# A change to a kernel

A Trainium2 kernel in raw Bass. Each change is traced through the code before it is run; then its result is given, and at the end why.

## The inputs

From the reference program:

~~~python
kernel_name = 'mk_decoder_postln_d1_seqx_r4_54f300'
~~~

The reference program's inputs, by name, type and shape:

~~~text
x: float32 [1, 2048, 256]
ctx_1024: float32 [1, 1601, 256]
L0_attn_wq: float32 [256, 256]
L0_attn_bq: float32 [256]
L0_attn_wk: float32 [256, 256]
L0_attn_bk: float32 [256]
L0_attn_wv: float32 [256, 256]
L0_attn_bv: float32 [256]
L0_attn_wo: float32 [256, 256]
L0_attn_bo: float32 [256]
L0_xattn_learnable_matrix: float32 [256, 256]
L0_ffn_shared_w1: float32 [1024, 256]
L0_ffn_shared_w2: float32 [256, 1024]
L0_ffn_experts_w1: float32 [8, 1024, 256]
L0_ffn_experts_w2: float32 [8, 256, 1024]
L0_ffn_gate_w: float32 [8, 256]
~~~

## The kernel

This version passes the check below. Parts that the changes do not touch are left out, as marked.

~~~python
import numpy as np
import concourse.bass as bass
from concourse import mybir
from contextlib import ExitStack
S = 2048
D = 256
H = 16
DH = D // H
CTX = 1601
HID = 1024
NE = 8
P = 128
DC = D // P
NT = S // P
QB = 512
NQ = S // QB
TPQ = QB // P
# ... lines 18 to 22 left out
WE = 2 * DC * HID
WU = NX * WE // H
TB = 2
TW = TB * P
# ... lines 27 to 29 left out
COLUMNS = 2 * S // P
NCOL = COLUMNS + NE
NEG = -1.0e30
WSCALE = 256.0
# ... lines 34 to 44 left out
    whole, share = [], {1: [], 2: []}
# ... lines 46 to 53 left out
        per = TPQ // quarters
# ... lines 55 to 59 left out
VW = 32
# ... lines 61 to 106 left out
        rows = group_rows(group, MROW)
        mm = nc.tensor.matmul(bank[:, at:at + w], qstack[rows, slot, t * P:(t + 1) * P],
                              kstack[rows, slot, c:c + w], start=True, stop=not diagonal)
# ... lines 110 to 120 left out
    step = places[1] - places[0] if len(places) > 1 else 1
# ... lines 122 to 139 left out
def decoder_layer(nc, x, xT, ctx_n, ctxT, wq, wk, wv, wo, b_qk, bv, bo, lm, w_all, gT, out):
    f32, f16, bf16, u32 = mybir.dt.float32, mybir.dt.float16, mybir.dt.bfloat16, mybir.dt.uint32
    ALU = mybir.AluOpType
    ACT = mybir.ActivationFunctionType
    X = mybir.AxisListType.X
# ... lines 145 to 151 stand in the diff
        def keep(name, shape, dt):
            return whole.enter_context(nc.sbuf_tensor(name, shape, dt))
        res = keep("res", [P, NT, D], f32)
# ... lines 155 to 161 stand in the diff
            attn = two.enter_context(nc.sbuf_tensor("attn", [P, NT, DH + D], f32))
            with ExitStack() as three:
                bo_rows = three.enter_context(nc.sbuf_tensor("bo_rows", [P, D], f32))
                values = three.enter_context(nc.sbuf_tensor("values", [P, H, NT, VW], f32))
                qstack = three.enter_context(nc.sbuf_tensor("qstack", [P, NSTACK, S], f16))
                kstack = three.enter_context(nc.sbuf_tensor("kstack", [P, NSTACK, S], f16))
                ident16 = three.enter_context(nc.sbuf_tensor("ident16", [P, 2, P], bf16))
                hide_keys = three.enter_context(nc.sbuf_tensor("hide_keys", [P, 2, P], bf16))
# ... lines 170 to 186 left out
            weights = two.enter_context(nc.sbuf_tensor("weights", [P, 2, NX * WE], f16))
            finish(nc, f32, f16, u32, ALU, ACT, X, res, attn, mats, wo_split, xm, gate_split, ident32, eps_col, w_split_d,
                   weights, rows_d, by_token, out)
def project(nc, f32, f16, ALU, ACT, x, xT, ctx_n, ctxT, wq, wk, wv, wo, b_qk, bv, bo, lm, gT,
# ... lines 191 to 194 left out
    with es:
        def sb(name, shape, dt):
            return es.enter_context(nc.sbuf_tensor(name, shape, dt))
        def sem(name):
            return es.enter_context(nc.semaphore(name))
# ... lines 200 to 204 left out
        g_in = sb("g_in", [P, DC, NE], f32)
# ... lines 206 to 216 left out
        xT_in = [sem(f"xT_in{q}") for q in range(NQ)]
# ... lines 218 to 222 left out
        pool_zeroed, pool_done, stacks_set = sem("pool_zeroed"), sem("pool_done"), sem("stacks_set")
        swapped, queries_swapped = sem("swapped"), sem("queries_swapped")
        qk_w_hi, qk_w_lo, x_hi, x_lo, vo_hi, vo_lo = sem("qk_w_hi"), sem("qk_w_lo"), sem("x_hi"), sem("x_lo"), sem("vo_hi"), sem("vo_lo")
# ... lines 226 to 228 left out
        NG = 4 * NQ
# ... lines 230 to 269 left out
        def _(act):
# ... lines 271 to 273 left out
            def first_half_x(q):
                cols = slice(q * QB, (q + 1) * QB)
                act.wait_ge(xT_in[q], 16)
                nc.scalar.activation(x_split[:, 0, :, cols], xT_sb[:, :, cols], ACT.Copy).then_inc(x_hi, 1)
            first_half_x(0)
            act.wait_ge(qk_bias_in, 16)
            for g in range(NG):
# ... lines 281 to 289 left out
                if g == OTHERS:
                    act.wait_ge(vo_w_in, 16 * 2)
# ... lines 292 to 299 stand in the diff
                nc.scalar.activation(values[:, :, t, 0:DH], vt_ps[t % 2][:, 0:D].rearrange("p (h d) -> p h d", d=DH),
                                     ACT.Copy).then_inc(v_copied, 1)
# ... lines 302 to 308 left out
        def _(pool):
# ... lines 310 to 315 left out
            nc.gpsimd.memset(values[:, :, :, DH:VW], 0.0).then_inc(pool_zeroed, 1)
            nc.gpsimd.memset(ident16[:, 0], 0.0).then_inc(pool_zeroed, 1)
# ... lines 318 to 325 stand in the diff
                                    base=0, pattern=[[-1, P]], channel_multiplier=1).then_inc(pool_done, 1)
# ... lines 327 to 357 left out
        def _(dve):
            def second_half_x(q):
                cols = slice(q * QB, (q + 1) * QB)
                dve.wait_ge(x_hi, q + 1)
                nc.vector.tensor_tensor(x_split[:, 1, :, cols], xT_sb[:, :, cols], x_split[:, 0, :, cols], ALU.subtract).then_inc(x_lo, 1)
# ... lines 363 to 383 left out
            for g in range(NG):
# ... lines 385 to 394 left out
                nc.vector.scalar_tensor_tensor(out=qk16[:, c, what, 1, cols], in0=qk_ps[g % 3][:], scalar=b_cols[:, what, c:c + 1],
                                               in1=qk16[:, c, what, 0, cols], op0=ALU.add, op1=ALU.subtract).then_inc(qk_lo, 1)
                take_pieces(pieces_behind("qk", g))
# ... lines 398 to 404 stand in the diff
                take_pieces(pieces_behind("m", n))
# ... lines 406 to 486 left out
        def sem(name):
            return es.enter_context(nc.semaphore(name))
# ... lines 489 to 495 left out
        ring = [es.enter_context(nc.psum_tensor(f"ring{i}", [P, QB], f32)) for i in range(NRING)]
# ... lines 497 to 684 left out
            def normalise(bank, h):
                turned = bank[:].rearrange("p (t b v) -> p t b v", t=TPQ, b=NQ)
                tiles = attn[:].rearrange("p (b t) d -> p t b d", t=TPQ)
                nc.vector.reciprocal(inv[:, h % 2], turned[:, :, :, DH:DH + 1]).then_inc(inv_ready, 1)
                dve.wait_ge(inv_ready, h + 1)
                nc.vector.tensor_tensor(tiles[:, :, :, (h + 1) * DH:(h + 2) * DH], turned[:, :, :, 0:DH],
                                        inv[:, h % 2].broadcast_to([P, TPQ, NQ, DH]), ALU.mult).then_inc(ring_done, 1)
# ... lines 692 to 711 left out
def finish(nc, f32, f16, u32, ALU, ACT, X, res, attn, mats, wo_split, xm, gate_split, ident32, eps_col, w_split_d,
           weights, rows_d, by_token, out):
    es = ExitStack()
    with es:
        def sb(name, shape, dt):
            return es.enter_context(nc.sbuf_tensor(name, shape, dt))
# ... lines 718 to 723 stand in the diff
        NALL = F0 + NC - HEAD
        LONE = F0 - 1 if HALVES % TB else None
# ... lines 726 to 732 stand in the diff
        work = sb("work", [P, 2 * 2 * DC * QB], f32)
        yT32 = work[:, 0:2 * DC * QB].rearrange("p (i c n) -> p i c n", i=2, c=DC)
        yT = [yT32[:, i].rearrange("p c n -> p (c n)").bitcast(f16).rearrange("p (s c n) -> p s c n", s=2, c=DC)
# ... lines 736 to 743 left out
        def region(first, *shape):
            names = "abcd"[:len(shape)]
            return heads[:, first:first + int(np.prod(shape))].rearrange(
# ... lines 747 to 753 stand in the diff
        key = region(at + NT * NE, NT, NE)
        hot = region(at + 2 * NT * NE, 2, NT, NE)
# ... lines 756 to 758 left out
        place = region(YR + NT * NE, NT, NE)
# ... lines 760 to 773 left out
        before = sb("before", [P, P], f32)
# ... lines 775 to 785 left out
        gates = sb("gates", [P, 2, NT], f32)
# ... lines 787 to 797 left out
        detour = sb("detour", [P, NCOL], f32)
# ... lines 799 to 805 stand in the diff
        f_mean_var = sb("f_mean_var", [P, NT, 2], f32)
# ... lines 807 to 809 left out
# ... lines 810 to 823 stand in the diff
        ones_zero, consts_ready = sem("ones_zero"), sem("consts_ready")
        chosen_step, count_step, counts_ready, place_step = sem("chosen_step"), sem("count_step"), sem("counts_ready"), sem("place_step")
        in_column_step, sort_ready, sort_read, index_step = sem("in_column_step"), sem("sort_ready"), sem("sort_read"), sem("index_step")
        tokens_ready, weights_known, dests_ready = sem("tokens_ready"), sem("weights_known"), sem("dests_ready")
# ... lines 828 to 834 stand in the diff
        f_stats_done, f_aggr_done, f_sd_done, f_rstd_done, f_shift_done = (
# ... lines 836 to 847 stand in the diff
            return n if n < R0 else n - F0 + HEAD
        def half_step(n):
            return isinstance(n, int) and H0 <= n < F0
        def groups(n):
            return 1 if isinstance(n, int) and n == LONE else TB
        def y_count(n, i):
            return n * TB + (i + 1) - (1 if isinstance(n, int) and LONE is not None and n > LONE else 0)
        def first_column(n):
            return (n - R0) * TB if not half_step(n) else COLUMNS + (n - H0) * TB
        def in_turn(engine, step, first, last):
# ... lines 858 to 860 left out
            with engine.Fori(0, pairs) as k:
                for j in range(2):
# ... lines 863 to 880 stand in the diff
                if c >= NG:
                    sp.wait_ge(combined, TB * (c - NG + 1))
                for r in range(2):
                    sp.dma_start(returned[:, c % NG, r],
                                 by_token[r * S + c * TW:r * S + (c + 1) * TW, :].rearrange("(t p) d -> p t d", p=P)
                                 ).then_inc(returned_in[c % NG], 16)
            def save(first_tile, tiles):
                sp.dma_start(out[first_tile * P:(first_tile + tiles) * P, :].rearrange("(t p) d -> p t d", p=P),
                             res[:, first_tile:first_tile + tiles]).then_inc(stored, 16)
            order = [c for c in range(NC - 1) if c != FINAL_BY_POOL]
# ... lines 891 to 901 left out
        def _(pool):
# ... lines 903 to 916 left out
# ... lines 917 to 929 stand in the diff
                for i in range(groups(n)):
                    at = first_column(n) + i
# ... lines 932 to 938 stand in the diff
            pool.wait_ge(dests_ready, 2)
            for n in range(R0, F0):
# ... lines 941 to 943 left out
            for c in range(NC):
                pool.wait_ge(scaled, TB * (c + 1))
                if c < NC - 2:
                    pool.wait_ge(y_done, y_count(c if c < HEAD else c - HEAD + F0, TB - 1))
                tiles = slice(c * TB, (c + 1) * TB)
                nc.gpsimd.tensor_tensor(res[:, tiles], res[:, tiles], returned[:, c % NG, 1], ALU.add).then_inc(pair_added, 1)
            pool.wait_ge(f_shift_done, 1)
            for t in range(FINAL_BY_POOL * TB, (FINAL_BY_POOL + 1) * TB):
                nc.gpsimd.tensor_scalar(res[:, t], res[:, t], f_mean_var[:, t, 0:1], f_rstd[:, t:t + 1],
                                        ALU.subtract, ALU.mult).then_inc(pool_final, 1)
        @block.scalar
        def _(act):
            def hi(n):
# ... lines 957 to 963 stand in the diff
                act.wait_ge(aggr_done, TPQ * (n + 1))
                if n >= 2:
                    act.wait_ge(rstd_done, n - 1)
                nc.scalar.activation(sd[:, n % 2], mean_var[:, n % 2, :, 1], ACT.Sqrt, bias=eps_col[:]).then_inc(sd_done, 1)
                act.wait_ge(shift_done, n + 1)
                for t in range(TPQ):
# ... lines 970 to 989 stand in the diff
                    act.wait_ge(h_ready, n * NB + (b + 1))
                    if not isinstance(n, int) or n >= 1 or b >= 2:
# ... lines 992 to 995 left out
                    act.wait_ge(silu_done, n * NB + (b + 1))
                    if not isinstance(n, int) or n >= 2:
                        act.wait_ge(y_ready, y_count(n - 2, groups(n - 2) - 1))
                    nc.scalar.activation(hid[:, parity, 0, b * HB:(b + 1) * HB, 0:w], h32, ACT.Copy).then_inc(hid_hi, 1)
            def scale_second(c):
                act.wait_ge(returned_in[c % NG], 32 * (c // NG + 1))
                for t in range(TB):
                    tile = c * TB + t
                    nc.scalar.activation(returned[:, c % NG, 1, t], returned[:, c % NG, 1, t], ACT.Copy,
                                         scale=gates[:, 1, tile:tile + 1]).then_inc(scaled, 1)
# ... lines 1006 to 1018 stand in the diff
            in_turn(act, step, 0, NALL)
            def deviation(first_tile, last_tile):
# ... lines 1021 to 1036 left out
        def _(pe):
# ... lines 1038 to 1045 stand in the diff
                    wait_read(n - 2)
                if step:
                    pe.wait_ge(ln_done, (n - NQ + 1))
                for c in range(DC):
                    for t in range(TPQ):
                        tile = g * TPQ + t
                        src = attn[:, tile, DH + c * P:DH + (c + 1) * P] if step == 0 else res[:, tile, c * P:(c + 1) * P]
# ... lines 1053 to 1080 stand in the diff
                pe.wait_ge(count_step, 5)
                pe.wait_ge(consts_ready, CONSTS)
                nc.tensor.matmul(rank, before[:], picked, start=True, stop=False)
# ... lines 1084 to 1090 stand in the diff
                    for t in range(NT):
                        mm = nc.tensor.matmul(sorted_ps[:, 0:width], in_column[:, r, t],
# ... lines 1093 to 1121 stand in the diff
                    for at, first_row, w in parts:
                        for j in range(HB):
# ... lines 1124 to 1135 stand in the diff
                    pe.wait_ge(y_done, y_count(n - 2, groups(n - 2) - 1))
                for i in range(groups(n)):
                    if i > 0 and half_step(n):
# ... lines 1139 to 1146 stand in the diff
                            pe.wait_ge(hid_lo, n * NB + (j // HB + 1))
                        for a, c in products:
                            mm = nc.tensor.matmul(bank[:, i], hid[:, parity, a, j, i * P:(i + 1) * P],
                                                  weights[:, c, bass.ds(at + (WE // 2 + j * D), D)],
                                                  start=(m == 0), stop=(m == 3 * HC - 1))
                            m += 1
# ... lines 1153 to 1183 stand in the diff
                g = n % NQ
                if n >= NQ:
                    dve.wait_ge(ln_done, n - NQ + 1)
                if n >= 2:
                    dve.wait_ge(ln_done, n - 1)
                nc.vector.tensor_tensor(summed[:, n % 2], ops[n % 2][:], res[:, g * TPQ:(g + 1) * TPQ], ALU.add).then_inc(added, 1)
                dve.wait_ge(added, n + 1)
                if n >= 2:
                    dve.wait_ge(sd_done, n - 1)
                for t in range(TPQ):
                    nc.vector.bn_stats(stats[:, n % 2, t], summed[:, n % 2, t]).then_inc(stats_done, 1)
                for t in range(TPQ):
                    dve.wait_ge(stats_done, n * TPQ + t + 1)
                    nc.vector.bn_aggr(mean_var[:, n % 2, t], stats[:, n % 2, t]).then_inc(aggr_done, 1)
            def find_scale(n):
                dve.wait_ge(sd_done, n + 1)
                nc.vector.reciprocal(rstd[:, n % 2], sd[:, n % 2]).then_inc(rstd_done, 1)
                dve.wait_ge(rstd_done, n + 1)
                nc.vector.scalar_tensor_tensor(out=shift[:, n % 2], in0=mean_var[:, n % 2, :, 0], scalar=-1.0,
                                               in1=rstd[:, n % 2], op0=ALU.mult, op1=ALU.mult).then_inc(shift_done, 1)
            def choose():
                steps = 0
                def then(instruction):
                    nonlocal steps
# ... lines 1208 to 1214 stand in the diff
                        then(nc.vector.scalar_tensor_tensor(out=rest, in0=hot[:, 0], scalar=NEG, in1=logits,
                                                            op0=ALU.mult, op1=ALU.add))
# ... lines 1217 to 1318 left out
            def find_gates():
# ... lines 1320 to 1322 left out
                nc.vector.reciprocal(gates[:, 0], den[:, :, 0]).then_inc(gates_step, 1)
                dve.wait_ge(gates_step, 2)
# ... lines 1325 to 1349 stand in the diff
                                            hid[:, parity, 0, chunks, 0:w], ALU.subtract).then_inc(hid_lo, 1)
            def take(n, parity):
                t, count = shared(n), groups(n)
                if t is None:
                    dve.wait_ge(y_ready, y_count(n, count - 1))
                    if not isinstance(n, int) or n >= R0 + 2:
# ... lines 1356 to 1362 stand in the diff
                if n == NALL - 2:
                    dve.wait_ge(combined, (t + 1) * TB)
                tiles = slice(t * TB, (t + 1) * TB)
# ... lines 1366 to 1373 left out
            def combine(c):
                dve.wait_ge(pair_added, c + 1)
                for t in range(TB):
                    tile = c * TB + t
                    nc.vector.scalar_tensor_tensor(out=res[:, tile], in0=returned[:, c % NG, 0, t], scalar=gates[:, 0, tile:tile + 1],
                                                   in1=res[:, tile], op0=ALU.mult, op1=ALU.add).then_inc(combined, 1)
                if c < NC - 2:
                    dve.wait_ge(combined, (c + 1) * TB)
                    find_stats(c * TB, (c + 1) * TB)
            def last_scale(part, first_tile, last_tile):
                tiles = slice(first_tile, last_tile)
                dve.wait_ge(f_sd_done, part)
                nc.vector.reciprocal(f_rstd[:, tiles], f_sd[:, tiles]).then_inc(f_rstd_done, 1)
                dve.wait_ge(f_rstd_done, part)
# ... lines 1388 to 1397 stand in the diff
                    for c in COMBINED_IN[n]:
                        combine(c)
                take(n, parity)
                if isinstance(n, int) and n == 0:
# ... lines 1402 to 1414 stand in the diff
            dve.wait_ge(y_done, y_count(n - 1, TB - 1))
            find_stats(EARLY, EARLY + TB)
            last_scale(1, 0, EARLY)
            dve.wait_ge(combined, NC * TB)
# ... lines 1419 to 1425 stand in the diff
            last_scale(2, EARLY, NT)
# ... lines 1427 to 1460 left out
~~~

## The check

Each version is built for the chip and then run in the instruction-level simulator with its race detector on. The run must end, and the outputs must be finite and agree with the reference within bounds. A version can fail by a data race, a semaphore race, a deadlock, NaN or inf, wrong values, a read of memory that it has not written, or a refusal by the build. The simulator fills memory that was never written with NaN and refuses most reads of bytes that still belong to an earlier tile. The race detector takes semaphore waits and drains, with what follows from them, as order. Queue order serves between TensorE's matmuls and transposes, except in the row-tile case below; on another engine it does not order a compute instruction's write after an earlier compute instruction's read, whatever the distance. It also counts as data races, when nothing orders them, two engines on one PSUM bank and 32-partition quadrant, reads included; two matmuls from different row tiles of one tiling mode into one bank and quadrant; and two Pool instructions in which different Q7 cores both read or both write the same 16 partitions, the cores being counted from each operand's start partition. A wait on an engine's compute instruction covers its earlier compute instructions. Most reads of SBUF or PSUM bytes last written under another tensor's name are refused, padding included.

## Change 1, to the kernel above

~~~diff
--- before.py
+++ after.py
@@ -145,7 +145,7 @@
     q_split = nc.dram_tensor("q_split", (2, D, S), f16).ap()
     k_split = nc.dram_tensor("k_split", (2, D, S), f16).ap()
     w_split_d = nc.dram_tensor("w_split_d", (2, P, NX * WE), f16).ap()
-    rows_d = nc.dram_tensor("rows_d", (S, D), f32).ap()
+    rows_d = nc.dram_tensor("rows_d", (S, 2 * D), f16).ap()
     by_token = nc.dram_tensor("by_token", (2 * S + NCOL * P, D), f32).ap()
     whole = ExitStack()
     with whole:
@@ -155,7 +155,7 @@
         mats = keep("mats", [P, 2 * DC * D], f32)
         wo_split = mats[:, 0:DC * D].bitcast(f16).rearrange("p (s c n) -> p s c n", s=2, c=DC)
         xm = mats[:, DC * D:].rearrange("p (c n) -> p c n", c=DC)
-        gate_split = keep("gate_split", [P, 2, DC, NE], f16)
+        gate_split = keep("gate_split", [P, 2, DC, VW], f16)
         ident32 = keep("ident32", [P, P], f32)
         eps_col = keep("eps_col", [P, 1], f32)
         with ExitStack() as two:
@@ -292,8 +292,9 @@
                     act.wait_ge(small_in, 16 * 3)
                     nc.scalar.activation(w_split[:, 2, 0], w_in[:, 2], ACT.Copy).then_inc(vo_hi, 1)
                     nc.scalar.activation(wo_split[:, 0], w_in[:, 3], ACT.Copy).then_inc(vo_hi, 1)
-                    nc.scalar.activation(gate_split[:, 0], g_in[:], ACT.Copy).then_inc(vo_hi, 1)
-            act.wait_ge(pool_zeroed, 6)
+                    act.wait_ge(pool_zeroed, 7)
+                    nc.scalar.activation(gate_split[:, 0, :, 0:NE], g_in[:], ACT.Copy).then_inc(vo_hi, 1)
+            act.wait_ge(pool_zeroed, 7)
             act.wait_ge(pool_done, 6)
             for t in range(NT):
                 act.wait_ge(v_ready, t + 1)
@@ -318,8 +319,9 @@
             nc.gpsimd.memset(hide_keys[:, 0], 0.0).then_inc(pool_zeroed, 1)
             nc.gpsimd.memset(hide_queries[:, 0], 0.0).then_inc(pool_zeroed, 1)
             nc.gpsimd.memset(ones_row[:], 1.0 / QK_SCALE).then_inc(pool_zeroed, 1)
+            nc.gpsimd.memset(gate_split[:], 0.0).then_inc(pool_zeroed, 1)
             nc.gpsimd.memset(partial[:], NEG * 10.0).then_inc(pool_done, 1)
-            pool.wait_ge(pool_zeroed, 6)
+            pool.wait_ge(pool_zeroed, 7)
             for row in MAX_ROWS:
                 nc.gpsimd.dma_start(kstack[row:row + 1, :, :].rearrange("o n s -> o (n s)"), ones_row[:]).then_inc(stacks_set, 16)
             nc.gpsimd.affine_select(out=ident16[:, 0], in_=ident16[:, 0], compare_op=ALU.not_equal, fill=1.0,
@@ -398,7 +400,7 @@
             for t in range(NT):
                 take_pieces(pieces_behind("v", t))
             nc.vector.tensor_tensor(wo_split[:, 1], w_in[:, 3], wo_split[:, 0], ALU.subtract).then_inc(vo_lo, 1)
-            nc.vector.tensor_tensor(gate_split[:, 1], g_in[:], gate_split[:, 0], ALU.subtract).then_inc(vo_lo, 1)
+            nc.vector.tensor_tensor(gate_split[:, 1, :, 0:NE], g_in[:], gate_split[:, 0, :, 0:NE], ALU.subtract).then_inc(vo_lo, 1)
             for t in range(CT):
                 take_pieces(pieces_behind("t", t))
             for n in range(DC * CT):
@@ -718,6 +720,8 @@
         def sem(name):
             return es.enter_context(nc.semaphore(name))
         HEAD = 4
+        FROM_ALL = 3
+        LOADED_FIRST = 4
         R0, H0 = HEAD, HEAD + FULL
         F0 = H0 + HALF_STEPS
         NC = S // TW
@@ -726,7 +730,6 @@
         HB = QB // TW
         NB = HC // HB
         NG = 4
-        NI = 3 * NQ
         NM = 2 * NQ
         PADT = NT // 2
         PADE = NE // 2
@@ -747,7 +750,8 @@
                 f"p ({' '.join(names)}) -> p {' '.join(names)}", **dict(zip(names[1:], shape[1:])))
         XR, YR = 2 * TB * D * 2, 3 * TB * D * 2
         returned = region(0, NG, 2, TB, D)
-        x_rows = region(XR, 2, TB, D)
+        x_rows = region(XR, 2, TB * D).bitcast(f16)
+        turned_logits = region(0, QB)
         y_rows = region(YR, 2, TB, D)
         at = XR // 2
         logits = region(at, NT, NE)
@@ -799,7 +803,9 @@
         token_u = sb("token_u", [P, NCOL], u32)
         dest_u = sb("dest_u", [P, NCOL], u32)
         weight_of = sb("weight_of", [P, FULL + NE], u32)
-        xT = mats[:].bitcast(f16).rearrange("p (i s c n) -> p i s c n", i=2, s=2, c=DC)
+        xT = mats[:].bitcast(f16).rearrange("p (i g s c n) -> p i g s c n", i=2, g=TB, s=2, c=DC)
+        x16 = weights[:, :, (NE - 1) * WE:NE * WE].rearrange("p a (t s d) -> p a t s d", s=2, d=D)
+        allT = weights[:, :, (NE - 2) * WE:(NE - 1) * WE].rearrange("p a (t s c n) -> p a t s c n", s=2, c=DC, n=P)
         hid32 = sb("hid32", [P, 2, QB], f32)
         hid = work[:].bitcast(f16).rearrange("p (i s j n) -> p i s j n", i=2, s=2, j=HC)
         f_stats = sb("f_stats", [P, NT, 6], f32)
@@ -810,14 +816,14 @@
         tps = [es.enter_context(nc.psum_tensor(f"turned{i}", [P, DC, QB], f32)) for i in range(2)]
         ops = [es.enter_context(nc.psum_tensor(f"ops{i}", [P, TPQ, D], f32)) for i in range(2)]
         hps = [tps[b // DC][:, b % DC] for b in range(NB)]
-        f_tps = [ops[0][:, TPQ // 2 * i:TPQ // 2 * (i + 1)].rearrange("p t d -> p (t d)").rearrange("p (c n) -> p c n", c=DC)
-                 for i in range(2)]
+        gates_ps = ops[0][:, 0:TPQ // 2].rearrange("p t d -> p (t d)")
+        logits_ps = ops[0][:, TPQ // 2:].rearrange("p t d -> p (t d)")
         yps = [ops[1][:, TPQ // 2 * i:TPQ // 2 * (i + 1)] for i in range(2)]
-        rank = ops[1][:, TPQ // 2, 0:NT * NE].rearrange("p (t e) -> p t e", e=NE)
-        total = ops[1][:, TPQ // 2, NT * NE:NT * NE + NE]
-        sorted_ps = ops[1][:, 0, 0:2 * COLUMNS]
+        rank = gates_ps[:, 0:NT * NE].rearrange("p (t e) -> p t e", e=NE)
+        total = gates_ps[:, NT * NE:NT * NE + NE]
+        sorted_ps = logits_ps[:, 0:2 * COLUMNS]
         CONSTS = 17
-        shared_in, routed_in = sem("shared_in"), sem("routed_in")
+        shared_in, routed_in, late_in, own_rows_in = sem("shared_in"), sem("routed_in"), sem("late_in"), [sem(f"own_rows_in{i}") for i in range(2)]
         turned, hi_done, lo_done = sem("turned"), sem("hi_done"), sem("lo_done")
         product, added, stats_done, aggr_done = sem("product"), sem("added"), sem("stats_done"), sem("aggr_done")
         sd_done, rstd_done, shift_done, ln_done = sem("sd_done"), sem("rstd_done"), sem("shift_done"), sem("ln_done")
@@ -828,7 +834,11 @@
         gap_found, gap_exp_done, gates_step = sem("gap_found"), sem("gap_exp_done"), sem("gates_step")
         rows_saved, returned_in = sem("rows_saved"), [sem(f"returned_in{g}") for g in range(NG)]
         rows_in, rows_out = [sem(f"rows_in{i}") for i in range(2)], [sem(f"rows_out{i}") for i in range(2)]
-        f_turned, x_hi, x_lo = sem("f_turned"), sem("x_hi"), sem("x_lo")
+        x16_hi, x16_lo = sem("x16_hi"), sem("x16_lo")
+        allT_in = [sem(f"allT_in{n}") for n in range(NC)]
+        xT_in = [sem(f"xT_in{i}") for i in range(2)]
+        gates_ready, gates_copied, logits_turned, logits_copied = (
+            sem("gates_ready"), sem("gates_copied"), sem("logits_turned"), sem("logits_copied"))
         h_ready, silu_done, hid_hi, hid_lo = sem("h_ready"), sem("silu_done"), sem("hid_hi"), sem("hid_lo")
         y_ready, y_done, scaled, pair_added, combined = (
             sem("y_ready"), sem("y_done"), sem("scaled"), sem("pair_added"), sem("combined"))
@@ -836,12 +846,10 @@
             sem("f_stats_done"), sem("f_aggr_done"), sem("f_sd_done"), sem("f_rstd_done"), sem("f_shift_done"))
         act_final, pool_final, dve_final, stored = sem("act_final"), sem("pool_final"), sem("dve_final"), sem("stored")
         SCALED_IN = {F0: (0, 1, 2), F0 + 1: (3, 4), F0 + 2: (5, 6), F0 + 3: (7,)}
-        COMBINED_IN = {F0 + 1: (0, 1, 2, 3), F0 + 2: (4, 5, 6), F0 + 3: (7,)}
+        COMBINED_IN = {F0: (0,), F0 + 1: (1, 2, 3), F0 + 2: (4, 5, 6), F0 + 3: (7,)}
         EARLY = (NC - 2) * TB
         FINAL_BY_POOL = NC - 3
         block = es.enter_context(nc.Block())
-        def los(n):
-            return n + 1 if n < NQ else n + 1 - NQ
         def shared(n):
             if not isinstance(n, int) or R0 <= n < F0:
                 return None
@@ -863,18 +871,53 @@
                     step(k * 2 + (start + j), (start + j) % 2)
             for n in range(start + 2 * pairs, last):
                 step(n, n % 2)
+        def xT_count(n, parity):
+            return (n - (1 if parity else 2)) * (16 // 2) if not isinstance(n, int) else (n - 1) // 2 * 16
+        def halves_of_rows(first_tile, tiles):
+            a, t = divmod(first_tile, NT // 2)
+            return (x16[:, a, t:t + tiles].rearrange("p t s d -> p (t s d)"),
+                    allT[:, a, t:t + tiles].rearrange("p t s c n -> p (t s c) n"))
         def rows_before(n, parity, per=16):
             return (n - R0 - (n - R0) % 2) * (per // 2) if isinstance(n, int) else (n - (R0 + (parity - R0) % 2)) * (per // 2)
+        def load_expert(queue, e, signal):
+            queue.dma_start(weights[:, :, e * WE:(e + 1) * WE],
+                            w_split_d[:, :, e * WE:(e + 1) * WE].rearrange("a p w -> p a w")).then_inc(signal, 16)
         @block.sync
         def _(sp):
             sp.dma_start(weights[:, :, NE * WE:], w_split_d[:, :, NE * WE:].rearrange("a p w -> p a w")).then_inc(shared_in, 16)
-            for e in range(NE):
-                sp.dma_start(weights[:, :, e * WE:(e + 1) * WE],
-                             w_split_d[:, :, e * WE:(e + 1) * WE].rearrange("a p w -> p a w")).then_inc(routed_in, 16)
+            for e in range(LOADED_FIRST):
+                load_expert(sp, e, routed_in)
             for g in range(NQ):
-                sp.wait_ge(ln_done, NQ + g + 1)
+                sp.wait_ge(x16_lo, g + 1)
+                for n in range(g * 2, g * 2 + 2):
+                    rows, turned_rows = halves_of_rows(n * TB, TB)
+                    sp.dma_start_transpose(turned_rows, rows).then_inc(allT_in[n], 16)
+                a, t = divmod(g * TPQ, NT // 2)
                 sp.dma_start(rows_d[g * QB:(g + 1) * QB, :].rearrange("(t p) d -> p t d", p=P),
-                             res[:, g * TPQ:(g + 1) * TPQ]).then_inc(rows_saved, 16)
+                             x16[:, a, t:t + TPQ].rearrange("p t s d -> p t (s d)")).then_inc(rows_saved, 16)
+            def turned_into(parity):
+                return xT[:, parity].rearrange("p g s c n -> p (g s c) n")
+            sp.wait_ge(product, NM)
+            for n in range(FROM_ALL, HEAD):
+                if n >= FROM_ALL + 2:
+                    sp.wait_ge(h_ready, (n - 1) * NB)
+                sp.dma_start_transpose(turned_into(n % 2), halves_of_rows(n * TB, TB)[0]).then_inc(xT_in[n % 2], 16)
+            def step(n, parity):
+                count = groups(n)
+                if shared(n) is None:
+                    sp.wait_ge(rows_in[parity], rows_before(n, parity, 16 * TB) + 16 * count)
+                else:
+                    sp.wait_ge(own_rows_in[parity], (n - F0) // 2 * 16 + 16)
+                sp.wait_ge(h_ready, (n - 1) * NB)
+                sp.dma_start_transpose(xT[:, parity, 0:count].rearrange("p g s c n -> p (g s c) n"),
+                                       x_rows[:, parity, 0:count * 2 * D]).then_inc(xT_in[parity], 16)
+                if n + 2 >= F0 and n + 2 < NALL:
+                    t = shared(n + 2)
+                    sp.wait_ge(xT_in[parity], xT_count(n, parity))
+                    sp.dma_start(x_rows[:, parity].rearrange("p (t d) -> p t d", t=TB),
+                                 rows_d[t * TW:(t + 1) * TW, :].rearrange("(t p) d -> p t d", p=P)).then_inc(own_rows_in[parity], 16)
+            for n in range(R0, NALL):
+                step(n, n % 2)
             for i in range(2):
                 sp.wait_ge(rows_out[i], 16 * sum(groups(n) for n in range(R0, F0) if n % 2 == i))
             for c in range(NC):
@@ -917,13 +960,27 @@
             pool.wait_ge(ones_zero, 1)
             nc.gpsimd.affine_select(out=before[:], in_=before[:], compare_op=ALU.is_gt, fill=0.0,
                                     base=0, pattern=[[1, P]], channel_multiplier=-1).then_inc(consts_ready, 1)
+            for g in range(NQ):
+                a, t = divmod(g * TPQ, NT // 2)
+                tiles = slice(g * TPQ, (g + 1) * TPQ)
+                pool.wait_ge(x16_hi, g + 1)
+                nc.gpsimd.tensor_tensor(x16[:, a, t:t + TPQ, 1], res[:, tiles], x16[:, a, t:t + TPQ, 0], ALU.subtract).then_inc(x16_lo, 1)
+                if LOADED_FIRST + g < NE - 2:
+                    load_expert(nc.gpsimd, LOADED_FIRST + g, late_in)
+            pool.wait_ge(gates_ready, 1)
+            pool.wait_ge(h_ready, FROM_ALL * NB)
+            load_expert(nc.gpsimd, NE - 2, late_in)
+            for n in range(FROM_ALL, HEAD):
+                pool.wait_ge(xT_in[n % 2], xT_count(n, n % 2))
+            pool.wait_ge(rows_saved, 16 * NQ)
+            load_expert(nc.gpsimd, NE - 1, late_in)
             def fetch(n):
                 if n >= R0 + 2:
-                    pool.wait_ge(f_turned, n - 1)
+                    pool.wait_ge(xT_in[n % 2], xT_count(n - 2, n % 2))
                 for i in range(groups(n)):
                     at = first_column(n) + i
                     nc.gpsimd.indirect_dma_start(
-                        out=x_rows[:, n % 2, i], out_offset=None,
+                        out=x_rows[:, n % 2, i * 2 * D:(i + 1) * 2 * D], out_offset=None,
                         in_=rows_d, in_offset=bass.IndirectOffsetOnAxis(ap=token_u[:, at:at + 1], axis=0)).then_inc(rows_in[n % 2], 16)
             def send(n):
                 pool.wait_ge(y_done, y_count(n, groups(n) - 1))
@@ -932,7 +989,6 @@
                     nc.gpsimd.indirect_dma_start(
                         out=by_token, out_offset=bass.IndirectOffsetOnAxis(ap=dest_u[:, at:at + 1], axis=0),
                         in_=y_rows[:, n % 2, i], in_offset=None).then_inc(rows_out[n % 2], 16)
-            pool.wait_ge(rows_saved, 16 * NQ)
             pool.wait_ge(tokens_ready, 1)
             for n in range(R0, R0 + 4):
                 fetch(n)
@@ -957,7 +1013,7 @@
                 act.wait_ge(turned, n + 1)
                 if n >= 2:
                     act.wait_ge(product, n - 1)
-                nc.scalar.activation(yT32[:, n % 2] if n // NQ == 1 else yT[n % 2][:, 0], tps[n % 2][:],
+                nc.scalar.activation(yT[n % 2][:, 0] if n < NQ else yT32[:, n % 2], tps[n % 2][:],
                                      ACT.Copy).then_inc(hi_done, 1)
             def normalise(n):
                 g = n % NQ
@@ -970,20 +1026,18 @@
                     ln = nc.scalar.activation(res[:, g * TPQ + t], summed[:, n % 2, t], ACT.Identity,
                                               bias=shift[:, n % 2, t:t + 1], scale=rstd[:, n % 2, t:t + 1])
                 ln.then_inc(ln_done, 1)
+            def first_halves(g):
+                a, t = divmod(g * TPQ, NT // 2)
+                act.wait_ge(ln_done, NQ + g + 1)
+                nc.scalar.activation(x16[:, a, t:t + TPQ, 0], res[:, g * TPQ:(g + 1) * TPQ], ACT.Copy).then_inc(x16_hi, 1)
             hi(0)
             hi(1)
-            for n in range(NI):
-                if n + 2 < NI:
+            for n in range(NM):
+                if n + 2 < NM:
                     hi(n + 2)
-                if n < NM:
-                    normalise(n)
-            act.wait_ge(ln_done, NM)
-            def first_half_x(n, parity):
-                w = groups(n) * P
-                act.wait_ge(f_turned, n + 1)
-                if not isinstance(n, int) or n >= 2:
-                    act.wait_ge(h_ready, n * NB - NB)
-                nc.scalar.activation(xT[:, parity, 0, :, 0:w], f_tps[parity][:, :, 0:w], ACT.Copy).then_inc(x_hi, 1)
+                normalise(n)
+                if n >= NQ:
+                    first_halves(n - NQ)
             def activate(n, parity):
                 w = groups(n) * P
                 for b in range(NB):
@@ -1006,13 +1060,9 @@
             def step(n, parity):
                 if not isinstance(n, int) or n + 1 < NALL:
                     activate(n + 1, 1 - parity)
-                if not isinstance(n, int) or n + 2 < NALL:
-                    first_half_x(n + 2, parity)
                 if isinstance(n, int) and n in SCALED_IN:
                     for c in SCALED_IN[n]:
                         scale_second(c)
-            first_half_x(0, 0)
-            first_half_x(1, 1)
             activate(0, 0)
             act.wait_ge(gap_found, 1)
             nc.scalar.activation(gap_exp[:], gap[:], ACT.Exp).then_inc(gap_exp_done, 1)
@@ -1038,8 +1088,8 @@
             products = ((0, 0), (0, 1), (1, 0))
             def wait_read(n):
                 pe.wait_ge(hi_done, n + 1)
-                if n // NQ != 1:
-                    pe.wait_ge(lo_done, los(n))
+                if n < NQ:
+                    pe.wait_ge(lo_done, n + 1)
             def turn_item(n):
                 step, g = divmod(n, NQ)
                 if n >= 2:
@@ -1053,28 +1103,44 @@
                         mm = nc.tensor.transpose(tps[n % 2][:, c, t * P:(t + 1) * P], src, ident32[:])
                 mm.then_inc(turned, 1)
             def multiply(n):
-                step = n // NQ
-                w = (wo_split, xm, gate_split)[step]
-                width = D if step < 2 else NE
                 wait_read(n)
                 if n >= 2:
                     pe.wait_ge(added, n - 1)
                 for t in range(TPQ):
-                    if step == 1:
+                    if n >= NQ:
                         for k in range(DC):
-                            mm = nc.tensor.matmul(ops[n % 2][:, t], yT32[:, n % 2, k, t * P:(t + 1) * P], w[:, k],
+                            mm = nc.tensor.matmul(ops[n % 2][:, t], yT32[:, n % 2, k, t * P:(t + 1) * P], xm[:, k],
                                                   start=(k == 0), stop=(k == DC - 1))
                         continue
                     m = 0
                     for k in range(DC):
                         for a, b in products:
-                            mm = nc.tensor.matmul(ops[n % 2][:, t, 0:width], yT[n % 2][:, a, k, t * P:(t + 1) * P],
-                                                  w[:, b, k], start=(m == 0), stop=(m == 5))
+                            mm = nc.tensor.matmul(ops[n % 2][:, t], yT[n % 2][:, a, k, t * P:(t + 1) * P],
+                                                  wo_split[:, b, k], start=(m == 0), stop=(m == 5))
                             m += 1
                 mm.then_inc(product, 1)
+            def multiply_gates():
+                pe.wait_ge(added, NM)
+                for n in range(NC):
+                    pe.wait_ge(allT_in[n], 16)
+                m = 0
+                for k in range(DC):
+                    for a, b in products:
+                        for g in range(NQ):
+                            half, t = divmod(g * TPQ, NT // 2)
+                            mm = nc.tensor.matmul(gates_ps[VW * g:VW * (g + 1), :].rearrange("p (t n) -> p t n", t=TPQ),
+                                                  gate_split[:, b, k], allT[:, half, t:t + TPQ, a, k],
+                                                  start=(m == 0), stop=(m == 5))
+                        m += 1
+                mm.then_inc(gates_ready, 1)
+            def turn_logits():
+                pe.wait_ge(gates_copied, 1)
+                for t in range(TPQ):
+                    mm = nc.tensor.transpose(logits_ps[:, t * P:(t + 1) * P], turned_logits[:, t * P:(t + 1) * P], ident32[:])
+                mm.then_inc(logits_turned, 1)
             turn_item(0)
-            for n in range(NI):
-                if n + 1 < NI:
+            for n in range(NM):
+                if n + 1 < NM:
                     turn_item(n + 1)
                 multiply(n)
             def rank_tokens():
@@ -1084,7 +1150,6 @@
                 nc.tensor.matmul(rank, ones[:], scan[0][:, PADT - 1:PADT - 1 + NT], start=False, stop=True)
                 nc.tensor.matmul(total, ones[:], scan[0][:, PADT + NT - 1], start=True, stop=True).then_inc(counts_ready, 1)
             def sort_tokens():
-                pe.wait_ge(y_done, y_count(0, TB - 1))
                 for r in (1, 0):
                     pe.wait_ge(in_column_step, 4 if r == 1 else 7)
                     width = COLUMNS * (r + 1)
@@ -1093,29 +1158,23 @@
                                               weighted[:, t, 0:width] if r == 1 else weighted[:, t, 2 * COLUMNS:],
                                               start=r == 1 and t == 0, stop=r == 0 and t == NT - 1)
                 mm.then_inc(sort_ready, 1)
-            def turn(n, parity):
-                t = shared(n)
-                if t is None:
-                    pe.wait_ge(rows_in[parity], rows_before(n, parity, 16 * TB) + 16 * groups(n))
-                if not isinstance(n, int) or n >= 2:
-                    pe.wait_ge(x_lo, n - 1)
-                for c in range(DC):
-                    cols = slice(c * P, (c + 1) * P)
-                    for i in range(groups(n)):
-                        mm = nc.tensor.transpose(f_tps[parity][:, c, i * P:(i + 1) * P],
-                                                 x_rows[:, parity, i, cols] if t is None else res[:, t * TB + i, cols], ident32[:])
-                mm.then_inc(f_turned, 1)
             def column(n, i):
                 if shared(n) is not None:
                     return NE * WE
                 at = n - R0 if not half_step(n) else FULL + (n - H0) * TB + i
                 return pe.value_load(weight_of[0:1, bass.ds(at, 1)], min_val=0, max_val=(NE - 1) * WE)
-            def widen(n, parity):
+            def widen(n, parity, behind={}):
                 if half_step(n):
                     parts = [(column(n, i), i * P, P) for i in range(groups(n))]
                 else:
                     parts = [(column(n, 0), 0, TW)]
-                pe.wait_ge(x_lo, n + 1)
+                if isinstance(n, int) and n < FROM_ALL:
+                    pe.wait_ge(allT_in[n], 16)
+                    a, t = divmod(n * TB, NT // 2)
+                    turned_rows = allT[:, a, t:t + TB]
+                else:
+                    pe.wait_ge(xT_in[parity], xT_count(n, parity))
+                    turned_rows = xT[:, parity]
                 for b in range(NB):
                     if not isinstance(n, int) or n >= 1:
                         pe.wait_ge(silu_done, n * NB + (b + 1 - NB))
@@ -1124,12 +1183,15 @@
                             m = 0
                             for k in range(DC):
                                 for a, c in products:
-                                    mm = nc.tensor.matmul(hps[b][:, j * TW + first_row:j * TW + first_row + w],
+                                    place = hps[b][:, j * TW + first_row:j * TW + first_row + w]
+                                    mm = nc.tensor.matmul(place.rearrange("p (g n) -> p g n", n=P),
                                                           weights[:, a, bass.ds(at + (k * HID + (b * HB + j) * P), P)],
-                                                          xT[:, parity, c, k, first_row:first_row + w],
+                                                          turned_rows[:, first_row // P:(first_row + w) // P, c, k],
                                                           start=(m == 0), stop=(m == 5))
                                     m += 1
                     mm.then_inc(h_ready, 1)
+                    if b in behind:
+                        behind[b]()
             def narrow(n, parity):
                 at = column(n, 0)
                 if not isinstance(n, int) or n >= 2:
@@ -1139,8 +1201,7 @@
                         at = column(n, i)
                     bank = yps[parity]
                     if isinstance(n, int) and n == NALL - 1 and i > 0:
-                        bank = yps[1 - parity]
-                        pe.wait_ge(y_done, y_count(n - 1, groups(n - 1) - 1))
+                        bank = ops[0]
                     m = 0
                     for j in range(HC):
                         if i == 0 and j % HB == 0:
@@ -1153,31 +1214,22 @@
                     mm.then_inc(y_ready, 1)
             def step(n, parity):
                 if isinstance(n, int) and n + 1 == R0:
-                    pe.wait_ge(routed_in, 16 * NE)
+                    pe.wait_ge(routed_in, 16 * LOADED_FIRST)
+                    pe.wait_ge(late_in, 16 * (NE - LOADED_FIRST))
                     pe.wait_ge(weights_known, 2)
                 if not isinstance(n, int) or n + 1 < NALL:
-                    widen(n + 1, 1 - parity)
-                if not isinstance(n, int) or n + 2 < NALL:
-                    turn(n + 2, parity)
-                if isinstance(n, int) and n == 1:
-                    pe.wait_ge(in_column_step, 1)
-                if isinstance(n, int) and n == 2:
-                    pe.wait_ge(sort_read, 2)
+                    widen(n + 1, 1 - parity, {1: multiply_gates, 2: turn_logits} if isinstance(n, int) and n == 0 else {})
                 narrow(n, parity)
+                if isinstance(n, int) and n == 0:
+                    rank_tokens()
                 if isinstance(n, int) and n == 1:
                     sort_tokens()
-            pe.wait_ge(added, NI)
-            turn(0, 0)
-            turn(1, 1)
             pe.wait_ge(shared_in, 16)
             widen(0, 0)
-            rank_tokens()
             in_turn(pe, step, 0, NALL)
         @block.vector
         def _(dve):
             def lo(n):
-                if n // NQ == 1:
-                    return
                 dve.wait_ge(hi_done, n + 1)
                 nc.vector.tensor_tensor(yT[n % 2][:, 1], tps[n % 2][:], yT[n % 2][:, 0], ALU.subtract).then_inc(lo_done, 1)
             def add_residual(n):
@@ -1208,7 +1260,10 @@
                     steps += 1
                     instruction.then_inc(chosen_step, 1)
                     dve.wait_ge(chosen_step, steps)
-                dve.wait_ge(added, NI)
+                dve.wait_ge(logits_turned, 1)
+                nc.vector.tensor_copy(logits.rearrange("p (g t) e -> p g t e", g=NQ),
+                                      logits_ps.rearrange("p (t g e) -> p g t e", g=NQ, e=VW)[:, :, :, 0:NE]).then_inc(logits_copied, 1)
+                dve.wait_ge(logits_copied, 1)
                 dve.wait_ge(consts_ready, CONSTS)
                 for r, found in enumerate((logits, rest)):
                     if r == 1:
@@ -1325,25 +1380,15 @@
                 nc.vector.tensor_tensor(gates[:, 1], gates[:, 0], gap_exp[:, :, 0], ALU.mult).then_inc(gates_step, 1)
             lo(0)
             lo(1)
-            for n in range(NI):
+            for n in range(NM):
                 dve.wait_ge(product, n + 1)
-                if n < NM:
-                    add_residual(n)
-                else:
-                    g = n - NM
-                    nc.vector.tensor_copy(logits[:, g * TPQ:(g + 1) * TPQ], ops[n % 2][:, :, 0:NE]).then_inc(added, 1)
-                if n + 2 < NI:
+                add_residual(n)
+                if n + 2 < NQ:
                     lo(n + 2)
-                if n < NM:
-                    find_scale(n)
-            def second_half_x(n, parity):
+                find_scale(n)
+            def second_halves(n, parity, banks=range(NB)):
                 w = groups(n) * P
-                dve.wait_ge(x_hi, n + 1)
-                nc.vector.tensor_tensor(xT[:, parity, 1, :, 0:w], f_tps[parity][:, :, 0:w], xT[:, parity, 0, :, 0:w],
-                                        ALU.subtract).then_inc(x_lo, 1)
-            def second_halves(n, parity):
-                w = groups(n) * P
-                for b in range(NB):
+                for b in banks:
                     chunks = slice(b * HB, (b + 1) * HB)
                     dve.wait_ge(hid_hi, n * NB + (b + 1))
                     nc.vector.tensor_tensor(hid[:, parity, 1, chunks, 0:w], hid32[:, b % 2].rearrange("p (j n) -> p j n", n=TW)[:, :, 0:w],
@@ -1356,7 +1401,7 @@
                         dve.wait_ge(rows_out[parity], rows_before(n, parity, 16 * TB))
                     nc.vector.tensor_copy(y_rows[:, parity, 0:count], yps[parity][:, 0:count]).then_inc(y_done, count)
                     return
-                dve.wait_ge(rows_saved, 16 * NQ)
+                dve.wait_ge(x16_lo, NQ)
                 if n == NALL - 1:
                     return
                 dve.wait_ge(y_ready, y_count(n, TB - 1))
@@ -1388,10 +1433,8 @@
                 nc.vector.scalar_tensor_tensor(out=f_shift[:, tiles], in0=f_mean_var[:, tiles, 0], scalar=-1.0,
                                                in1=f_rstd[:, tiles], op0=ALU.mult, op1=ALU.mult).then_inc(f_shift_done, 1)
             def step(n, parity):
-                if not isinstance(n, int) or n + 1 < NALL:
+                if not isinstance(n, int) or 0 < n < NALL - 1:
                     second_halves(n + 1, 1 - parity)
-                if not isinstance(n, int) or n + 2 < NALL:
-                    second_half_x(n + 2, parity)
                 if isinstance(n, int) and n == 0:
                     spread(1)
                 if isinstance(n, int) and n in COMBINED_IN:
@@ -1402,13 +1445,15 @@
                     spread(0)
                 if isinstance(n, int) and n == 1:
                     index_rows()
-            second_half_x(0, 0)
-            second_half_x(1, 1)
+            second_halves(0, 0)
+            dve.wait_ge(gates_ready, 1)
+            nc.vector.tensor_copy(turned_logits, gates_ps).then_inc(gates_copied, 1)
             choose()
             find_gap()
             count_tiles()
-            second_halves(0, 0)
+            second_halves(1, 1, range(0, 2))
             place_tokens()
+            second_halves(1, 1, range(2, NB))
             find_gates()
             in_turn(dve, step, 0, NALL)
             n = NALL - 1
@@ -1419,7 +1464,7 @@
             for i in range(TB):
                 tile = (NC - 1) * TB + i
                 dve.wait_ge(y_ready, y_count(n, i))
-                nc.vector.scalar_tensor_tensor(out=res[:, tile], in0=yps[(n + i) % 2][:, i], scalar=1.0 / WSCALE, in1=res[:, tile],
+                nc.vector.scalar_tensor_tensor(out=res[:, tile], in0=(yps[n % 2], ops[0])[i][:, i], scalar=1.0 / WSCALE, in1=res[:, tile],
                                                op0=ALU.mult, op1=ALU.add).then_inc(y_done, 1)
                 dve.wait_ge(y_done, y_count(n, i))
                 find_stats(tile, tile + 1)
~~~

### Trace

**Step 1: the hunks in order.**
- `rows_d` becomes (2048, 512) f16.
- `gate_split` becomes [P,2,2,32], 64 to 256 bytes.
- `FROM_ALL = 3` and `LOADED_FIRST = 4` are new and `NI` goes.
- `x_rows` becomes f16 and `turned_logits` is heads 0:512.
- `xT` over `mats` gets a group axis. `x16` and `allT` lie in the expert 7 and expert 6 slots of `weights`.
- PSUM: `gates_ps` and `logits_ps` are the two banks of `ops[0]`, and `rank`, `total` and `sorted_ps` move there from `ops[1]`.
- Semaphores: `late_in`, `own_rows_in`, `x16_hi/lo`, `allT_in`, `xT_in` and four gate semaphores are added; `f_turned`, `x_hi` and `x_lo` go. `COMBINED_IN` gains F0: (0,).
- SP transposes by DMA and reloads shared rows. Pool makes low halves and loads experts 4 to 7. ACT makes high halves. PE loses `turn` and gains `multiply_gates` and `turn_logits`. DVE reads the new places; `second_halves(1)` moves ahead of the loop.

**Step 2: gate padding.** Could DVE's or ACT's write meet the memset of `gate_split[:]`? ACT waits `pool_zeroed, 7` before writing 0:NE. DVE reads ACT's half and inherits that order through the `vo_hi` chain, whose DVE wait is in left-out lines. Columns 8:32 hold zeros, so 32-wide stationary operands bring no NaN. Growth is 192 bytes; the full sum cannot be formed from the printed lines.

**Step 3: layouts.** `x16` per half is 8·2·256 = 4096 = WE, and `allT` is 8·2·2·128 = 4096. The transpose input is [P, 1024] in order (t s d) and its output is eight blocks of 128 in order (t s c), so block 4t+2s+c receives d-chunk c. `xT` holds 2·2·2·2·128 = 2048 f16, the size of `mats`. `widen` selects `[:, groups, c, k]`, giving [P, 2, 128] against a 256-column place. Shapes agree.

**Step 4: gate product.** Each g writes partitions 32g to 32g+31 of one bank with its own `start`. The Trainium skill's PSUM page says `first_mm` clears a bank only on the quadrants written, so the four open groups do not disturb one another. All have K = 128, so there are no different row tiles. `pe.wait_ge(added, NM)` covers the earlier DVE reads of `ops`. Transposed logits land at t·128+32g+e, and the copy's `(t g e)` view restores tile 4g+t. `gates_copied` precedes later writes of `gates_ps`; `in_column_step` follows `logits_copied` for `sorted_ps`.

**Step 5: is there a start-up cycle?** DVE does `second_halves(0,0)`, freeing ACT's `activate(0)`. PE's `widen(1)` runs banks 0 and 1, then `multiply_gates`, needing `allT_in[0..7]`. These need only `x16_hi` from ACT's main loop and `x16_lo` from Pool. DVE copies gates, PE turns logits, DVE chooses and finds the gap, ACT takes the exp and reaches `activate(1)`. DVE splits `second_halves(1)` around `place_tokens`, and PE reaches `rank_tokens` after `narrow(0)`, which needs only `hid_lo` 4. No cycle shows in these lines.

**Step 6: expert slots.** Pool waits `gates_ready` and `h_ready, 12`, so `widen(0..2)` and the gate product have read `allT` before expert 6 lands. For expert 7 it waits `xT_in[1]` at xT_count(3,1) = 16 and `rows_saved` 64; the other eight transposes are covered through `gates_ready`. `late_in` totals 4·16 = 64, matching PE's wait. Both overwrites are ordered.

**Step 7: transposed group buffers.** First SP trip n=4: wait `rows_in[0]` 32, then `h_ready` 12, then transpose into `xT[:,0]`; `xT_in[0]` reaches 16 = xT_count(4,0). For n=6, h_ready 20 proves `widen(4)` has read `xT[:,0]`, and the count is 32. Register forms give (5-1)·8 = 32 and (6-2)·8 = 32. Pool's `fetch(6)` waits `xT_in[0]` 16, so the x_rows slot has been read. Steady state closes.

**Step 8: shared rows.** NALL = F0+4. At n = F0-2 and F0-1, SP waits `xT_in[parity]` at xT_count(n), then loads x_rows for F0 and F0+1. At n = F0 and F0+1 it does so for F0+2 and F0+3. `own_rows_in` counts are 16, 16, 32, 32, as waited. At n = F0+2 the test `n + 2 < NALL` is false, and also at F0+3. Those trips end with the issue of `dma_start_transpose(..., x_rows[:, parity, 0:1024])`, with no wait by SP on its completion.

**Step 9: what does SP issue next?** It waits `rows_out[i]` for sends R0 to F0-1, then runs `for c in range(NC)` with `if c >= NG: sp.wait_ge(combined, ...)`. For c = 0 to 3 that condition gives no wait. Destinations are `returned[:, c % NG, r]`, where `returned = region(0, NG, 2, TB, D)` takes 2·2·256 = 1024 f32 per c. So c=2 fills heads 2048:3072. `x_rows = region(XR, 2, TB * D)` with XR = 2·2·256·2 = 2048 is also 2048:3072. The bytes are the same.

**Step 10: can an indirect order save it?** The final transpose waited `h_ready, (F0+2)*4`, which proves `widen(F0+1)`, hence the transpose for F0+1 only. `rows_out` proves sends of routed groups, gated by `y_done` up to F0-1; none depends on `xT_in` for F0+2 or F0+3. PE waits for those transposes in `widen(F0+2)` and `widen(F0+3)`, but SP waits for nothing from PE after them before c=2. The first wait in that loop is `combined` at c=4. The Trainium skill's DMA page says two DMAs through one engine or queue are unordered and only the completion semaphore orders them. The final transpose's read of `x_rows` and the c=2 load's write are therefore unordered. The old code had no x_rows read in these last groups, since shared groups came from `res`.

**Step 11: remaining places.** `take` waits `x16_lo, NQ`, so Pool's and ACT's reads of `res` precede its update. The last narrow uses `ops[0][:, 1]`, and DVE reads that same place through `(yps[n % 2], ops[0])[i][:, i]`; the rank was read long before. `combine(0)` at F0 needs ACT's scale in step F0 and Pool's add, neither waiting on a later DVE step in the visible lines. `x_rows` transposes all come from SP, a single transposing stream.

**Step 12: weighing.** Start-up, gate arithmetic and the expert overlays look ordered. The tail does not: `returned` slot 2 shares bytes with `x_rows` while up to two transposes may still be reading them, on every schedule without an ordering wait. The forecast is a data race in SBUF, reported when the c=2 returned rows are loaded.

Verdict before the run: it fails with a data race (chance of passing: 8 in 100).

### Result

The version failed with a data race.

~~~text
RaceCondition: Single-core race (core 0)
WRITE(attn) without proper synchronization with prior op READ(attn) that updates xT_in0 to 192, but this WRITE only waited on xT_in0 >= 176. Both are SDMA packets (numbered per (queue, engine) ring, over the whole run, in the order their producers registered them): prior is packets on HWDGE queue of SP (qSPDynamicHW) engines 0,1,2,3,4,5,6,7,8,9,10,11,12,13,14,15 (#315 on engine 0); current is packets on HWDGE queue of SP (qSPDynamicHW) engines 0,1,2,3,4,5,6,7,8,9,10,11,12,13,14,15 (#321 on engine 0): the two DMAs spray these bytes over their engines differently (or the simulator does not know  [cut]
Prior Instruction I-7887 :  SP DmaTransposeAnt wait:S[h_ready]>=100 out=[dt.float16@mats_set:[[2048, 128], [128, 8], [1, 128]]] in=[dt.float16@attn_set+4096:[[8704, 128], [1, 1024]]] tile_src_rows=16 tile_src_cols=128  update:S[xT_in0]+=16
Current Instruction I-7897 :  SP DMACopy out=[dt.float32@attn_set+2048:[[4352, 128], [256, 2], [1, 256]]] in=[dt.float32@by_token_set+131072:[[256, 128], [32768, 2], [1, 256]]] queue=qSPDynamicHW mode=Copy oob_is_err=True cce_op=AluOpType.bypass single_packet=False ant_dge_precooked=True  update:S[returned_in2]+=16
~~~

## Trying a fix

Steps 9 and 10 found this. I-7887 is the transpose of group 26, raising `xT_in0` to 192; SP had waited only for 176. I-7897 is the `returned[:, 2, 0]` load, at f32 offset 2048. A repair by waits needs the completion of both parities' last transposes, since `r = 1` overwrites the other.

~~~diff
--- before.py
+++ after.py
@@ -919,4 +919,6 @@
             for n in range(R0, NALL):
                 step(n, n % 2)
+            for n in range(NALL - 2, NALL):
+                sp.wait_ge(xT_in[n % 2], xT_count(n, n % 2))
             for i in range(2):
                 sp.wait_ge(rows_out[i], 16 * sum(groups(n) for n in range(R0, F0) if n % 2 == i))
~~~

Each parity's last transpose must now complete before any returned row is loaded, so both halves of `x_rows` are free; group 26 gives 25 // 2 * 16 = 192. No cycle appears: SP had already waited for `widen(F0+2)`, which needs no returned row, and the added waits need only transposes already issued. The remaining risk is a tail fault in scaling, combining or the final PSUM read that this race hid. Chance of passing: 87 in 100.

The patched version passed the check.

The patched version passed, not run on a chip, so the two waits cure the reported race: SP now holds the completion of the last transpose on each parity before it loads any returned row. The run does not test either wait alone. The `c = 0` and `c = 1` loads, which touch no byte of `x_rows`, can no longer overlap those transposes; waiting just before `c = 2` would leave that overlap possible. The change's parts stay. The try names the wrong group for the wait that SP had already made: its last wait on `h_ready`, for (F0+2)*4, proves `widen(F0+1)`, not `widen(F0+2)`. There is still no cycle, because both transposes are issued before the new waits and need nothing further from SP.

## Why change 1 failed

The deciding rule is on the Trainium skill's DMA page: nothing orders DMAs across engines, and the order that a kernel author has is the completion semaphore. Within one ring a later write does come after an earlier read, but a DMA's packets may be spread over engines.

Before the change PE, not a DMA, read `x_rows`, and for routed groups alone; those transposes came before the sends that `rows_out` counts. Shared groups came from `res`.

A chip could therefore transpose overwritten rows (not run); whether these bytes share an engine is not settled.

The trace in hindsight. The forecast was right, and steps 8 to 10 decided it: the two ranges recount to the same bytes, and no SP wait covers the completion of the last transposes before c=2.

Step 10 states its rule too broadly. Two DMAs in one ring do have an order for this pair, a later write after an earlier read; what leaves these two unordered is that their packets may be spread over engines differently.

Step 7's counts (16, 32, 32, `h_ready` 20), step 6's `late_in` 64, step 5's `hid_lo` 4 and step 3's 4096 recount. Step 2's DVE order and step 5's start-up order on ACT and DVE rested partly on left-out lines. The patched version keeps all of those lines, so its pass supports them under the check without settling each one. No second fault was named.

To carry over. When a compute-engine read of a buffer becomes a DMA read, recheck every later write to an overlay of that buffer: its issuer must know the last read complete, directly or through a chain, as by a wait for its completion semaphore, unless the write is a DMA whose packets for these bytes are known to follow the read's in the same ring.
